# ViT block: patch embedding, long-convolution token mixing, expert-routed feed-forward network

A Trainium2 kernel in raw Bass, and a series of changes to it. Each change is traced through the code, then its result is given.

The kernel keeps all 197 tokens of 128 images in the SBUF tensor `H`, one image per partition. `stage_a` builds patch tokens and the filter `kpad`, and `stage_b` normalises and convolves along the tokens with skewed matmuls. `stage_c` works in two waves of 74 and 123 tokens: the scalar, tensor and vector engines compute gate logits and destinations, `ready[w]` announces them, and gpsimd scatters rows into the DRAM tensor `rows` sorted by expert. Then 105 tiles of 256 rows pass through load, normalise, transpose, two matmul layers in split fp16 and a scatter to `out`, using buffers laid over the wave 0 rows of `H`. The engines are ordered by explicit semaphores, with slots rotating by two or four.

## The inputs

The reference program's inputs, by name, type and shape:

~~~text
x: float32 [128, 3, 224, 224]
cls_tok: float32 [1, 1, 192]
L0_tok_W_proj: float32 [192, 768]
L0_tok_b_proj: float32 [192]
L0_attn_w1: float32 [16, 3]
L0_attn_b1: float32 [16]
L0_attn_w2: float32 [16, 16]
L0_attn_b2: float32 [16]
L0_attn_w3: float32 [192, 16]
L0_attn_b3: float32 [192]
L0_attn_freq: float32 [16]
L0_attn_deltas_abs: float32 [192]
L0_attn_bias: float32 [192]
L0_ffn_Wg: float32 [192, 4]
L0_ffn_bg: float32 [4]
L0_ffn_W1: float32 [4, 192, 768]
L0_ffn_b1: float32 [4, 768]
L0_ffn_W2: float32 [4, 768, 192]
L0_ffn_b2: float32 [4, 192]
~~~

## The kernel

This version passes the check below. Parts that the changes do not touch are left out, as marked.

~~~python
from contextlib import ExitStack
import math
import concourse.bass as bass
from concourse import mybir
P = 128
F32 = mybir.dt.float32
F16 = mybir.dt.float16
I32 = mybir.dt.int32
ALU = mybir.AluOpType
ACT = mybir.ActivationFunctionType
AX_X = mybir.AxisListType.X
B, IC, IMG = 128, 3, 224
PS = 16
G = IMG // PS
L = 1 + G * G
D = 192
E = 4
HID = 768
FO = 16
EPS = 1e-5
KC = IC * PS * PS // P
ROWS = 8
CHUNK = ROWS * IMG
HALF = G // 2
HT = HALF * P
CG = 4
NCG = D // CG
L1 = L - P
PADDED = P - 1 + L
SKEW_SLOTS = 4
ROW = 196
STAT0, STAT1, TOKEN = 192, 193, 194
TS = 256
NB = HID // P
WAVES = (74, 123)
TG = 4
PB = 2 * D // P
AHEAD = 6
WSCALE = 64.0
LOW = 64
NOWHERE = 1 << 20
MAGIC = 1.5 * 2.0 ** 23
WAVE_TILES = tuple((n * P + E * (TS - 1)) // TS for n in WAVES)
NT = sum(WAVE_TILES)
W1F = E * HID
W2F = E * NB * D
WF = 2 * W1F + W2F
SEND, SEND_FIRST = 4, 6
assert SEND_FIRST + SEND * WAVE_TILES[0] >= 2 * WAVE_TILES[1]
assert sum(WAVES) == L and WAVE_TILES[0] % 4 == 0 and TG % 2 == 0
def vit_block(nc, x, cls_tok, wprojT, b_proj, zT, trow, fw1T, fw2T, fw3T, fcols, f3cols,
              w_gate, b_gate, w1, b1c, w2, b2, ident_d, triu_d, tokno_d, padno_d, tileno_d, out):
    kpad = nc.dram_tensor("kpad", (D, PADDED), F32).ap()
    wsplit = nc.dram_tensor("wsplit", (P, 2 * WF), F16).ap()
    rows = nc.dram_tensor("rows", (NT * TS, ROW), F32).ap()
    out_rows = out.rearrange("b t c -> (b t) c")
    x_chunks = x.rearrange("b c (r y) w -> b c r (y w)", y=ROWS)
    with ExitStack() as whole:
        def sem(name):
            return whole.enter_context(nc.semaphore(name))
        def sb(stack, name, shape, dt=F32):
            return stack.enter_context(nc.sbuf_tensor(name, shape, dt))
        H = sb(whole, "H", [P, L, ROW])
# ... lines 64 to 70 left out
def stage_a(nc, sem, sb, H, Hflat, ident, x_chunks, cls_tok, wprojT, b_proj, zT, trow, fw1T, fw2T, fw3T,
            fcols, f3cols, w1, w2, ident_d, kpad, wsplit):
    with ExitStack() as st:
# ... lines 74 to 79 left out
        tp = [st.enter_context(nc.psum_tensor(f"tp{i}", [P, 1024], F32)) for i in range(2)]
        acc = st.enter_context(nc.psum_tensor("acc", [P, 8, 256], F32))
# ... lines 82 to 86 left out
        def stage(parts, n):
            v = Hflat[0:parts, at[0]:at[0] + n]
            at[0] += n
            return v
# ... lines 91 to 106 left out
 sem(s) for s in ("turned", "high", "low", "half_acc", "bn_done", "stats_done"))
# ... lines 108 to 114 left out
        @block.sync
        def _(sp):
            sp.dma_start(ident[:, :], ident_d).then_inc(consts_in, 16)
            for dst, src in ((z_s, zT), (t_s, trow.partition_broadcast(96)), (fw1_s, fw1T), (fw2_s, fw2T),
                             (fw3_s, fw3T), (fc, fcols), (f3[:, 0:6], f3cols)):
                sp.dma_start(dst, src).then_inc(consts_in, 16)
            sp.dma_start(bp[:, :], b_proj.partition_broadcast(P)).then_inc(consts_in, 16)
            sp.dma_start(wp_raw, wprojT.rearrange("(k p) e -> p k e", p=P)).then_inc(consts_in, 16)
            for k in range(KC):
                sp.dma_start(xr[:, k, :], x_chunks[:, k // 2, k % 2, :]).then_inc(chunk_in[k], 16)
            with sp.Fori(1, G) as gy:
                for k in range(KC):
                    for c in range(2):
                        sp.wait_ge(ordered[c], 2 * KC * gy - KC + k + 1)
                    sp.dma_start(xr[:, k, :], x_chunks[:, k // 2, bass.ds(2 * gy + k % 2, 1), :]
                                 .rearrange("b o w -> b (o w)")).then_inc(chunk_in[k], 16)
            sp.wait_ge(kpad_out, 16)
            sp.wait_ge(wsplit_out, 16)
        @block.scalar
        def _(act):
            act.dma_start(H[:, 0, 0:D], cls_tok.partition_broadcast(P)).then_inc(cls_in, 16)
            act.dma_start(w_raw[:, 0:W1F].rearrange("p (e h) -> p e h", e=E),
                          w1[:, 0:P, :].rearrange("e c h -> c e h")).then_inc(wraw_in, 16)
            for s in range(2):
                act.dma_start(w_raw[s * LOW:(s + 1) * LOW, W1F:2 * W1F].rearrange("p (e h) -> p e h", e=E),
                              w1[:, P:D, :].rearrange("e c h -> c e h")).then_inc(wraw_in, 16)
            act.dma_start(w_raw[:, 2 * W1F:WF].rearrange("p (k c) -> p k c", c=D),
                          w2.rearrange("e (k p) c -> p (e k) c", p=P)).then_inc(wraw_in, 16)
            act.wait_ge(consts_in, 16 * 10)
            act.activation(wp[:, 0, :, :], wp_raw, ACT.Copy, scale=WSCALE).then_inc(wsp_hi, 1)
            for n in range(2):
                act.wait_ge(f_dve, 7 * n + 7)
                act.activation(hid, ang, ACT.Sin).then_inc(f_act, 1)
            act.wait_ge(f_dve, 15)
            for h in range(2):
                act.activation(decay[:, h, :], t_s, ACT.Exp, scale=f3[:, 6 + h:7 + h]).then_inc(f_act, 1)
            act.wait_ge(wraw_in, 64)
            act.activation(w_hl[:, 0, :], w_raw, ACT.Copy, scale=WSCALE).then_inc(wsp_hi, 1)
            act.wait_ge(wsp_lo, 2)
            act.dma_start(wsplit, w_hl.rearrange("p h f -> p (h f)")).then_inc(wsplit_out, 16)
            def high_part(n, q):
                act.wait_ge(turned, q + 1)
                wait(act, half_acc, 2 * (q - 1))
                act.activation(xh[:, n % 2, :], tp[n % 2][:, 0:HT], ACT.Copy).then_inc(high, 1)
            def order(n, gy, q):
                act.wait_ge(chunk_in[n % KC], 16 * (gy + 1))
                wait(act, turned, q - 1)
                dst, src = patches(n, 0)
                act.activation(dst, src, ACT.Copy).then_inc(ordered[0], 1)
            order(0, 0, 0)
            order(1, 0, 1)
            for n in range(2 * KC):
                high_part(n, n)
                order((n + 2) % (2 * KC), (n + 2) // (2 * KC), n + 2)
            with act.Fori(1, G - 1) as gy:
                for n in range(2 * KC):
                    high_part(n, 2 * KC * gy + n)
                    order((n + 2) % (2 * KC), gy + (n + 2) // (2 * KC), 2 * KC * gy + n + 2)
            for n in range(2 * KC):
                high_part(n, 2 * KC * (G - 1) + n)
                if n + 2 < 2 * KC:
                    order(n + 2, G - 1, 2 * KC * (G - 1) + n + 2)
# ... lines 177 to 229 left out
        def _(dve):
# ... lines 231 to 237 left out
            dve.scalar_tensor_tensor(wp[:, 1, :, :], wp_raw, WSCALE, wp[:, 0, :, :], ALU.mult,
                                     ALU.subtract).then_inc(wsp_lo, 1)
            for n in range(2):
                dve.wait_ge(f_mm, n + 1)
# ... lines 242 to 262 left out
            dve.scalar_tensor_tensor(w_hl[:, 1, :], w_raw, WSCALE, w_hl[:, 0, :], ALU.mult,
                                     ALU.subtract).then_inc(wsp_lo, 1)
            def pairs(v):
                return v.rearrange("p t (h s) -> p t h s", h=2)[:, :, :, 1:3]
# ... lines 267 to 271 left out
            def low_part(n, q):
                dve.wait_ge(high, q + 1)
                dve.tensor_tensor(xl[:, n % 2, :], tp[n % 2][:, 0:HT], xh[:, n % 2, :], ALU.subtract).then_inc(low, 1)
            def tokens_out(hn, t0):
                for i0, i1, c in ((0, 4, 1), (4, HALF, 2)):
# ... lines 277 to 290 left out
            SHARE = (0, 2, 3, 5, 6, 7)
            def half_steps(half, hn, first=False, last=False):
                q0 = KC * hn
                for k in range(1, KC):
# ... lines 295 to 315 left out
        @block.gpsimd
        def _(pool):
            def order(n, gy, q):
                waits(pool, (consts_in, 16 * 10), (chunk_in[n % KC], 16 * (gy + 1)), (turned, q - 1))
                dst, src = patches(n, 1)
                pool.tensor_copy(dst, src).then_inc(ordered[1], 1)
            order(0, 0, 0)
            order(1, 0, 1)
            pool.wait_ge(f_dve, 20)
            pool.dma_start(kpad.rearrange("(h p) l -> p h l", h=2), kp).then_inc(kpad_out, 16)
            for n in range(2, 2 * KC):
                order(n, 0, n)
            with pool.Fori(1, G) as gy:
                for n in range(2 * KC):
                    order(n, gy, 2 * KC * gy + n)
            pool.wait_ge(kpad_out, 16)
def stage_b(nc, sem, sb, H, ident, kpad):
    with ExitStack() as st:
# ... lines 334 to 342 left out
        tp0 = st.enter_context(nc.psum_tensor("tp0b", [P, 2, 512], F32))
        tp1 = st.enter_context(nc.psum_tensor("tp1b", [L1, 2, 512], F32))
        yps = st.enter_context(nc.psum_tensor("yps", [P, 2, CG, 256], F32))
# ... lines 346 to 349 left out
        block = st.enter_context(nc.Block())
        def skew_dma(sp, g, s):
            src = kpad[bass.ds(CG * g, CG), 0:L]
            src = bass.AP(src.tensor, src.offset, [[1, P], [PADDED, CG], [1, L]])
            sp.dma_start(skew[:, s, :, :], src).then_inc(skew_in[s], 16)
        @block.sync
        def _(sp):
            for s in range(SKEW_SLOTS):
                skew_dma(sp, s, s)
            with sp.Fori(1, NCG // SKEW_SLOTS) as it:
                for s in range(SKEW_SLOTS):
                    g = it * SKEW_SLOTS + s
                    sp.wait_ge(conv, g - SKEW_SLOTS + 1)
                    skew_dma(sp, g, s)
        @block.vector
        def _(dve):
            n = [0]
            def step(ins):
                ins.then_inc(ln1, 1)
                n[0] += 1
                dve.wait_ge(ln1, n[0])
            m_even, s_even, m_odd, s_odd = (H[:, :, D + c] for c in range(4))
            step(dve.tensor_tensor(m1[:, :], m_even, m_odd, ALU.add))
            step(dve.tensor_scalar(m1[:, :], m1[:, :], 0.5, None, ALU.mult))
            step(dve.tensor_tensor(t1[:, :], m_even, m_odd, ALU.subtract))
            step(dve.scalar_tensor_tensor(t1[:, :], t1[:, :], 0.25 * D, t1[:, :], ALU.mult, ALU.mult))
            step(dve.tensor_tensor(v1[:, :], s_even, s_odd, ALU.add))
            step(dve.tensor_tensor(v1[:, :], v1[:, :], t1[:, :], ALU.add))
            step(dve.tensor_scalar(v1[:, :], v1[:, :], 1.0 / D, EPS, ALU.mult, ALU.add))
            dve.wait_ge(ln1_sqrt, 1)
            step(dve.reciprocal(rs[:, :], t1[:, :]))
            step(dve.tensor_tensor(t1[:, :], rs[:, :], rs[:, :], ALU.mult))
            step(dve.tensor_tensor(t1[:, :], t1[:, :], v1[:, :], ALU.mult))
            step(dve.tensor_scalar(t1[:, :], t1[:, :], -0.5, 1.5, ALU.mult, ALU.add))
            step(dve.tensor_tensor(rs[:, :], rs[:, :], t1[:, :], ALU.mult))
            def scale(g, s):
                dve.wait_ge(centred, g + 1)
                wait(dve, turned, g - 1)
                dve.tensor_tensor(u[:, s, :, ::-1], dif[:, s, :, :],
                                  rs[:, :].rearrange("p (o t) -> p o t", o=1).to_broadcast([P, CG, L]),
                                  ALU.mult).then_inc(normed, 1)
            def add(g, s):
                dve.wait_ge(conv, g + 1)
                h = Hc[:, bass.ds(CG * g, CG), :]
                dve.tensor_tensor(h, yps[:, s, :, 0:L], h, ALU.add).then_inc(added, 1)
            scale(0, 0)
            scale(1, 1)
            with dve.Fori(0, NCG // 2 - 1) as it:
                for s in range(2):
                    scale(2 * it + s + 2, s)
                    add(2 * it + s, s)
            for s in range(2):
                add(NCG - 2 + s, s)
            dve.wait_ge(added, NCG)
        @block.gpsimd
        def _(pool):
            pool.wait_ge(ln1, 2)
            def centre(g, s):
                wait(pool, normed, g - 1)
                pool.tensor_tensor(dif[:, s, :, :], Hc[:, bass.ds(CG * g, CG), :],
                                   m1[:, :].rearrange("p (o t) -> p o t", o=1).to_broadcast([P, CG, L]),
                                   ALU.subtract).then_inc(centred, 1)
            centre(0, 0)
            centre(1, 1)
            with pool.Fori(1, NCG // 2) as it:
                for s in range(2):
                    centre(2 * it + s, s)
        @block.scalar
        def _(act):
            act.wait_ge(ln1, 7)
            act.activation(t1[:, :], v1[:, :], ACT.Sqrt).then_inc(ln1_sqrt, 1)
            def evacuate(g, s):
                act.wait_ge(turned, g + 1)
                wait(act, conv, g - 1)
                act.activation(uT0[:, s, :], tp0[:, s, :], ACT.Copy).then_inc(evac0, 1)
                act.activation(uT1[:, s, :], tp1[:, s, :], ACT.Copy).then_inc(evac0, 1)
            evacuate(0, 0)
            evacuate(1, 1)
            with act.Fori(1, NCG // 2) as it:
                for s in range(2):
                    evacuate(2 * it + s, s)
        @block.tensor
        def _(pe):
            def turn(g, s):
                pe.wait_ge(normed, g + 1)
                wait(pe, evac0, 2 * (g - 1))
                for c in range(CG):
                    pe.transpose(tp0[:, s, c * P:(c + 1) * P], u[:, s, c, L1:L], ident[:, :])
                    mm = pe.transpose(tp1[:, s, c * P:(c + 1) * P], u[:, s, c, 0:L1], ident[:, :])
                mm.then_inc(turned, 1)
            def convolve(g, s, slot, uses):
                pe.wait_ge(evac0, 2 * g + 2)
                pe.wait_ge(skew_in[slot], 16 * uses)
                wait(pe, added, g - 1)
                for c in range(CG):
                    o = yps[:, s, c, :]
                    t = slice(c * P, (c + 1) * P)
                    pe.matmul(o[:, 0:L], uT0[:, s, t], skew[:, slot, c, :], start=(c % 2 == 0), stop=False,
                              skip_group_check=True)
                    mm = pe.matmul(o[:, P:L], uT1[:, s, t], skew[0:L1, slot, c, P - L1:P], start=False, stop=True,
                                   skip_group_check=True)
                mm.then_inc(conv, 1)
            turn(0, 0)
            turn(1, 1)
            for s in range(SKEW_SLOTS):
                convolve(s, s % 2, s, 1)
                turn(s + 2, s % 2)
            with pe.Fori(1, NCG // SKEW_SLOTS - 1) as it:
                for s in range(SKEW_SLOTS):
                    g = it * SKEW_SLOTS + s
                    convolve(g, s % 2, s, it + 1)
                    turn(g + 2, s % 2)
            for s in range(SKEW_SLOTS):
                g = NCG - SKEW_SLOTS + s
                convolve(g, s % 2, s, NCG // SKEW_SLOTS)
                if g + 2 < NCG:
                    turn(g + 2, s % 2)
GROUPS = tuple((n + TG - 1) // TG for n in WAVES)
def gate_groups(eng, w, group):
    g0, g1 = sum(GROUPS[:w]), sum(GROUPS[:w + 1])
    def tokens(g):
        return 0 if g >= g1 else TG if g < g1 - 1 else WAVES[w] - TG * (GROUPS[w] - 1)
# ... lines 472 to 477 left out
    for g in range(g0 + 2 + 2 * pairs, g1):
        group(g, g % 2, tokens(g), tokens(g + 1))
def tile_loop(eng, tile):
    for i in range(4):
        tile(i, i, 0, first=i == 0)
    with eng.Fori(1, NT // 4 - 1) as it:
        for r in range(4):
            tile(4 * it + r, r, it)
    for i in range(4 * (NT // 4 - 1), NT):
        tile(i, i % 4, i // 4, last=i == NT - 1)
def waits(eng, constant, *counts):
    counts = [(sem, value if isinstance(value, int) else eng.to_reg(value)) for sem, value in counts]
    eng.wait_ge(*constant)
    for sem, value in counts:
        wait(eng, sem, value)
def wait(eng, sem, value):
    if isinstance(value, int) and value <= 0:
        return
    eng.wait_ge(sem, value)
def stage_c(nc, sem, sb, H, Hflat, ident, w_gate, b_gate, b1c, b2, triu_d, tokno_d, padno_d, tileno_d,
            wsplit, rows, out_rows):
    with ExitStack() as st:
        w1s = sb(st, "w1s", [P, 2, 2 * W1F], F16)
        b1s = sb(st, "b1s", [P, E * NB])
        b2s = sb(st, "b2s", [P, E, D])
        dest = [sb(st, f"dest{w}", [P, n], I32) for w, n in enumerate(WAVES)]
        paddest = [sb(st, f"paddest{w}", [P, 8], I32) for w in range(2)]
        padrow = sb(st, "padrow", [P, ROW])
        experts = sb(st, "experts", [1, NT], I32)
        gate_stack = ExitStack()
        gs = gate_stack
        NW = max(P, *WAVES)
        wg_raw = sb(gs, "wg_raw", [P, PB, 2 * E])
        wg = sb(gs, "wg", [P, PB, 2, 2 * E], F16)
        bg = sb(gs, "bg", [P, E])
        triu = sb(gs, "triu", [P, P])
        ones = sb(gs, "ones", [P, NW])
        padno = sb(gs, "padno", [P, 8])
        padpos = sb(gs, "padpos", [P, 8])
        padt = sb(gs, "padt", [P, 8])
        tileno = sb(gs, "tileno", [1, NT])
        tilee = sb(gs, "tilee", [1, NT])
        tilet = sb(gs, "tilet", [1, NT])
        tokno = sb(gs, "tokno", [P, L], I32)
        bn = sb(gs, "bn2", [P, L, 6])
        v2 = sb(gs, "v2", [P, NW])
        t2 = sb(gs, "t2", [P, NW])
        xn4 = sb(gs, "xn4", [P, 2, TG, D])
        hTh = sb(gs, "hTh", [P, 2, TG // 2 * PB * P], F16)
        hTl = sb(gs, "hTl", [P, 2, TG // 2 * PB * P], F16)
        lg = (xn4[:, :, :, :].rearrange("p s i c -> p (s i c)")[:, 0:(NW + NW % 2) * E]
              .rearrange("p (t e) -> p t e", e=E))
        oh = sb(gs, "oh", [P, E, NW])
        pos = sb(gs, "pos", [P, E, NW])
        mx = sb(gs, "mx", [P, NW])
        cnt = sb(gs, "cnt", [P, 8 * E])
        gate_stack.close()
        w2s = sb(st, "w2s", [P, 2, W2F], F16)
        at = [0]
        def take(shape, dt=F32, parts=P):
            n = math.prod(shape) * (1 if dt != F16 else 2) // (1 if dt != F16 else 4)
            v = Hflat[0:parts, at[0]:at[0] + n]
            at[0] += n
            assert at[0] <= WAVES[0] * ROW
            if dt != F32:
                v = v.bitcast(dt)
            names = "abcd"[:len(shape)]
            return v.rearrange(f"p ({' '.join(names)}) -> p {' '.join(names)}", **dict(zip(names[1:], shape[1:])))
        xt = take([4, 2, ROW])
        xn = take([2, 2, D])
        xT = take([2, 2 * TS], F16)
        xTl = take([2, TS], F16)
        gel = take([NB, TS])
        gh = take([2, NB, TS], F16)
        gl = take([2, NB, TS], F16)
        z = take([2, 2, ROW])
        zi = [take([2]).bitcast(I32) for s in range(2)]
        ps = st.enter_context(nc.psum_tensor("cps", [P, 8, 512], F32))
        cc, w1_in, w2_in, sorted0, sorted1 = (sem(s) for s in ("c_consts", "w1_in", "w2_in", "sorted0", "sorted1"))
        g_bn, g_sqrt, g_norm, g_turn, g_high, g_low, g_logit, g_step, wg_high, wg_low = (
            sem(s) for s in ("g_bn", "g_sqrt", "g_norm", "g_turn", "g_high", "g_low", "g_logit",
                             "g_step", "wg_high", "wg_low"))
        ready = [sem(f"dest_ready{w}") for w in range(2)]
        oh_ready, cnt_ready, stats_ready = sem("oh_ready"), sem("cnt_ready"), sem("stats_ready")
        x_in = [sem(f"x_in{s}") for s in range(4)]
        scattered = [sem(f"scattered{s}") for s in range(2)]
        (xn_ready, xT_turned, xT_high, xT_low, g1_done, gel_done, gh_done, gs_done, y_done, z_done, o_done,
         zi_done) = (
            sem(s) for s in ("xn_ready", "xT_turned", "xT_high", "xT_low", "g1_done", "gel_done", "gh_done",
                             "gs_done", "y_done", "z_done", "o_done", "zi_done"))
        block = st.enter_context(nc.Block())
        def turned_tokens(s):
            return ps[:, 2 * s:2 * s + 2, :].rearrange("p a b -> p (a b)")[:, 0:TG // 2 * PB * P]
        def expert_of(eng, i):
            return eng.value_load(experts[0:1, bass.ds(i, 1)], min_val=0, max_val=E - 1)
        def x_rows(i):
            return rows[bass.ds(TS * i, TS), :].rearrange("(p j) c -> p (j c)", j=2)
        def send(pool, w, n0, n1):
            for n in range(n0, n1):
                t = n - WAVES[w]
                source, place = ((H[:, sum(WAVES[:w]) + n, :], dest[w][:, n:n + 1]) if t < 0 else
                                 (padrow[:, :], paddest[w][:, t:t + 1]))
                pool.indirect_dma_start(out=rows, out_offset=bass.IndirectOffsetOnAxis(ap=place, axis=0),
                                        in_=source, in_offset=None, bounds_check=NT * TS - 1,
                                        oob_is_err=False).then_inc((sorted0, sorted1)[w], 16)
        @block.sync
        def _(sp):
            for dst, src in ((wg_raw[:, :, :], w_gate),
                             (bg[:, :], b_gate.partition_broadcast(P)), (triu[:, :], triu_d),
                             (padno[:, :], padno_d), (tileno[:, :], tileno_d), (tokno[:, :], tokno_d),
                             (b1s[:, :], b1c),
                             (b2s[:, :, :].rearrange("p e c -> p (e c)"),
                              b2.rearrange("e c -> (e c)").partition_broadcast(P))):
                sp.dma_start(dst, src).then_inc(cc, 16)
            for h in range(2):
                sp.dma_start(w1s[:, h, :], wsplit[:, h * WF:h * WF + 2 * W1F]).then_inc(w1_in, 16)
            sp.wait_ge(ready[1], 1)
            for h in range(2):
                sp.dma_start(w2s[:, h, :], wsplit[:, h * WF + 2 * W1F:(h + 1) * WF]).then_inc(w2_in, 16)
            def load(i, s):
                wait(sp, xn_ready, i - 3)
                wait(sp, z_done, i - 3)
                sp.dma_start(xt[:, s, :, :].rearrange("p j c -> p (j c)"), x_rows(i)).then_inc(x_in[s], 16)
            n0 = WAVE_TILES[0]
            sp.wait_ge(sorted0, 16 * 2 * WAVE_TILES[0])
            for i in range(4):
                load(i, i)
            with sp.Fori(1, n0 // 4) as it:
                for s in range(4):
                    load(4 * it + s, s)
            sp.wait_ge(sorted1, 16 * 2 * WAVE_TILES[1])
            with sp.Fori(n0 // 4, NT // 4) as it:
                for s in range(4):
                    load(4 * it + s, s)
            for i in range(NT // 4 * 4, NT):
                load(i, i % 4)
        @block.vector
        def _(dve):
            n = [0]
            def step(ins):
                ins.then_inc(g_step, 1)
                n[0] += 1
                dve.wait_ge(g_step, n[0])
            dve.wait_ge(cc, 16 * 8)
            step(dve.memset(padrow[:, :], 0.0))
            step(dve.tensor_scalar(padrow[:, TOKEN:TOKEN + 1].bitcast(I32), padrow[:, 0:1], float(NOWHERE), None, ALU.add))
            step(dve.memset(ones[:, :], 1.0))
            step(dve.tensor_copy(H[:, :, TOKEN].bitcast(I32), tokno[:, :]))
            dve.wait_ge(wg_high, 1)
            dve.scalar_tensor_tensor(wg[:, :, 1, :], wg_raw[:, :, :], WSCALE, wg[:, :, 0, :], ALU.mult,
                                     ALU.subtract).then_inc(wg_low, 1)
            def stats(t):
                dve.bn_stats(bn[:, bass.ds(t, 1), :].rearrange("p o s -> p (o s)"),
                             H[:, bass.ds(t, 1), 0:D].rearrange("p o c -> p (o c)")).then_inc(g_bn, 1)
            with dve.Fori(0, WAVES[0] // 9) as it:
                for i in range(9):
                    stats(9 * it + i)
            for t in range(WAVES[0] // 9 * 9, WAVES[0]):
                stats(t)
            t0, tile0 = 0, 0
            for w, nw in enumerate(WAVES):
                nt = WAVE_TILES[w]
                dve.wait_ge(g_bn, t0 + nw)
                mean, var = H[:, t0:t0 + nw, STAT0], H[:, t0:t0 + nw, STAT1]
                v, t_, r = v2[:, 0:nw], t2[:, 0:nw], mx[:, 0:nw]
                m_even, s_even, m_odd, s_odd = (bn[:, t0:t0 + nw, c] for c in (1, 2, 4, 5))
                step(dve.tensor_tensor(t_, m_even, m_odd, ALU.subtract))
                step(dve.scalar_tensor_tensor(t_, t_, 0.25 * D, t_, ALU.mult, ALU.mult))
                step(dve.tensor_tensor(v, s_even, s_odd, ALU.add))
                step(dve.tensor_tensor(v, v, t_, ALU.add))
                step(dve.tensor_tensor(mean, m_even, m_odd, ALU.add))
                step(dve.tensor_scalar(mean, mean, 0.5, None, ALU.mult))
                dve.tensor_scalar(v, v, 1.0 / D, EPS, ALU.mult, ALU.add).then_inc(stats_ready, 1)
                dve.wait_ge(g_sqrt, w + 1)
                step(dve.reciprocal(r, t_))
                step(dve.tensor_tensor(t_, r, r, ALU.mult))
# ... lines 654 to 659 left out
                def group(g, s, k, ahead, w=w):
                    dve.wait_ge(g_high, g + 1)
                    wait(dve, g_logit, g - 1)
                    dve.tensor_tensor(hTl[:, s, :], turned_tokens(s), hTh[:, s, :], ALU.subtract).then_inc(g_low, 1)
                    if w == 0:
                        for i in range(AHEAD):
                            stats(AHEAD * g + WAVES[0] + i)
                gate_groups(dve, w, group)
                if w == 0:
                    for t in range(WAVES[0] + AHEAD * GROUPS[0], L):
                        stats(t)
                dve.wait_ge(g_logit, sum(GROUPS[:w + 1]))
                lw, np_ = lg[:, 0:nw, :], (nw + 1) // 2
                parts = (ps[:, 4:6, :].rearrange("p a b -> p (a b)")[:, 0:4 * E * np_]
# ... lines 674 to 698 left out
                step(dve.tensor_tensor(base, end, size, ALU.subtract))
                step(dve.tensor_tensor(gap, size, tot, ALU.subtract))
                step(dve.tensor_tensor_scan(pad_at, ones[:, 0:E], gap, 0.0, ALU.mult, ALU.add))
                pw = pos[:, :, 0:nw]
                step(dve.tensor_tensor(pw, pw, column[:, :, 0:nw], ALU.subtract))
                step(dve.tensor_tensor(pw, before[:, :, 0:nw], pw, ALU.add))
                step(dve.tensor_tensor(pw, pw, base.rearrange("p (e o) -> p e o", o=1).to_broadcast([P, E, nw]), ALU.add))
                step(dve.tensor_tensor(pw, pw, oh[:, :, 0:nw], ALU.mult))
                step(dve.tensor_reduce(v, pw.rearrange("p e t -> p t e"), AX_X, ALU.add))
                step(dve.tensor_scalar(dest[w][:, :], v, float(TS * tile0), None, ALU.add))
                step(dve.tensor_scalar(padpos[:, :], padno[:, :], tot[:, 0:1], None, ALU.add))
                for e in range(1, E):
                    step(dve.tensor_scalar(padt[:, :], padno[:, :], pad_at[:, e - 1:e], tot[:, e:e + 1], ALU.is_ge, ALU.mult))
                    step(dve.tensor_tensor(padpos[:, :], padpos[:, :], padt[:, :], ALU.add))
                step(dve.tensor_scalar(paddest[w][:, :], padpos[:, :], float(TS * tile0), None, ALU.add))
                te, tt, tn = (a[:, tile0:tile0 + nt] for a in (tilee, tilet, tileno))
                step(dve.tensor_scalar(te, tn, base[0:1, 1:2], None, ALU.is_ge))
                for e in range(2, E):
                    step(dve.tensor_scalar(tt, tn, base[0:1, e:e + 1], None, ALU.is_ge))
                    step(dve.tensor_tensor(te, te, tt, ALU.add))
                dve.tensor_copy(experts[:, tile0:tile0 + nt], te).then_inc(ready[w], 1)
                dve.wait_ge(ready[w], 1)
                t0 += nw
                tile0 += nt
            def split_x(i, s):
                dve.wait_ge(xT_high, i + 1)
                dve.tensor_tensor(xTl[:, s, :], ps[:, 7, 0:TS], xT[:, s, 0:TS], ALU.subtract).then_inc(xT_low, 1)
                dve.tensor_tensor(xT[0:LOW, s, TS:2 * TS], ps[LOW:P, 7, TS:2 * TS], xT[LOW:P, s, TS:2 * TS],
                                  ALU.subtract).then_inc(xT_low, 1)
            def split_h(i, s, b):
                dve.wait_ge(gel_done, NB * i + b + 2)
# ... lines 730 to 732 left out
                dve.tensor_tensor(gl[:, s, b:b + 2, :], gel[:, b:b + 2, :], gh[:, s, b:b + 2, :],
                                  ALU.subtract).then_inc(gs_done, 1)
            def output(i, s):
                dve.wait_ge(y_done, i + 1)
                dve.wait_ge(z_done, i + 1)
                dve.scalar_tensor_tensor(z[:, s, :, 0:D], ps[:, 5 + s, :].rearrange("p (j c) -> p j c", j=2)[:, :, 0:D],
                                         1 / WSCALE, z[:, s, :, 0:D], ALU.mult, ALU.add).then_inc(o_done, 1)
            def tile(i, r, it, first=False, last=False):
                split_h(i, r % 2, 0)
                split_h(i, r % 2, 2)
                if not last:
                    split_x(i + 1, (r + 1) % 2)
                split_h(i, r % 2, 4)
                if not first:
                    output(i - 1, (r + 1) % 2)
# ... lines 748 to 751 left out
        def _(act):
            act.wait_ge(cc, 16 * 8)
            act.activation(wg[:, :, 0, :], wg_raw[:, :, :], ACT.Copy, scale=WSCALE).then_inc(wg_high, 1)
            for w, nw in enumerate(WAVES):
                act.wait_ge(stats_ready, 2 * w + 1)
                act.activation(t2[:, 0:nw], v2[:, 0:nw], ACT.Sqrt).then_inc(g_sqrt, 1)
                act.wait_ge(stats_ready, 2 * w + 2)
                def normalise(g, s, k=TG, w=w):
                    wait(act, g_turn, g - 1)
                    tb = TG * (g - sum(GROUPS[:w])) + sum(WAVES[:w])
                    for i in range(k):
                        t = tb + i
                        row = H[:, bass.ds(t, 1), :].rearrange("p o c -> p (o c)")
                        act.activation(xn4[:, s, i, :], row[:, 0:D], ACT.Identity, bias=row[:, STAT1:STAT1 + 1],
                                       scale=row[:, STAT0:STAT0 + 1]).then_inc(g_norm, 1)
                def group(g, s, k, ahead):
                    if ahead:
                        normalise(g + 1, 1 - s, ahead)
                    act.wait_ge(g_turn, g + 1)
                    wait(act, g_logit, g - 1)
                    act.activation(hTh[:, s, :], turned_tokens(s), ACT.Copy).then_inc(g_high, 1)
                g0 = sum(GROUPS[:w])
                normalise(g0, g0 % 2)
                gate_groups(act, w, group)
            def norm_x(i, x_slot, s, uses):
                act.wait_ge(x_in[x_slot], 16 * uses)
                wait(act, xT_turned, i - 1)
                for j in range(2):
                    row = xt[:, x_slot, j, :]
                    a = act.activation(xn[:, s, j, :], row[:, 0:D], ACT.Identity, bias=row[:, STAT1:STAT1 + 1],
                                       scale=row[:, STAT0:STAT0 + 1])
                a.then_inc(xn_ready, 1)
            def high_x(i, s):
                act.wait_ge(xT_turned, i + 1)
                wait(act, g1_done, NB * (i - 1))
                act.activation(xT[:, s, :], ps[:, 7, :], ACT.Copy).then_inc(xT_high, 1)
            def gelu(i, b, r, ex):
                bank = (2 * r + b) % 4
                act.wait_ge(g1_done, NB * i + b + 1)
                wait(act, gs_done, NB // 2 * (i - 1) + b // 2 + 1)
                act.activation(gel[:, b, :], ps[:, bank, 0:TS], ACT.Gelu,
                               bias=b1s[:, bass.ds(NB * ex + b, 1)], scale=1 / WSCALE).then_inc(gel_done, 1)
            def tile(i, r, it, first=False, last=False):
                ex = expert_of(act, i)
                for b in range(NB):
                    gelu(i, b, r, ex)
                    if b == 2 and not last:
                        high_x(i + 1, (r + 1) % 2)
                    if b == 4 and not (isinstance(i, int) and i + 2 >= NT):
                        norm_x(i + 2, (r + 2) % 4, r % 2, it + (r + 2) // 4 + 1)
            act.wait_ge(ready[1], 1)
            norm_x(0, 0, 0, 1)
            norm_x(1, 1, 1, 1)
            high_x(0, 0)
            tile_loop(act, tile)
        @block.tensor
        def _(pe):
            pe.wait_ge(cc, 16 * 8)
            pe.wait_ge(wg_low, 1)
            for w, nw in enumerate(WAVES):
                def turn(g, s, k=TG, w=w):
                    pe.wait_ge(g_norm, TG * (g - sum(GROUPS[:w])) + sum(WAVES[:w]) + k)
                    wait(pe, g_high, g - 1)
                    wait(pe, g_low, g - 1)
                    for i in range((k + 1) // 2 * PB):
                        mm = pe.transpose(turned_tokens(s)[:, i * P:(i + 1) * P],
                                          xn4[:, s, :, :].rearrange("p i c -> p (i c)")[:, i * P:(i + 1) * P], ident[:, :])
                    mm.then_inc(g_turn, 1)
                def logits(g, s, k=TG, w=w):
                    pe.wait_ge(g_low, g + 1)
                    tb = TG * (g - sum(GROUPS[:w]))
                    psl = ps[:, 4:6, :].rearrange("p a b -> p (a b)")
                    for i in range((k + 1) // 2 * PB):
# ... lines 825 to 827 left out
                        mm = pe.matmul(psl[:, bass.ds(c, 2 * E)], hTl[:, s, blk], wg[:, n, 0, :],
                                       start=False, stop=(n == PB - 1), skip_group_check=True)
                    mm.then_inc(g_logit, 1)
                g0 = sum(GROUPS[:w])
                if w:
                    pe.wait_ge(ready[w - 1], 1)
                def group(g, s, k, ahead):
                    if ahead:
                        turn(g + 1, 1 - s, ahead)
                    logits(g, s, k)
# ... lines 838 to 845 left out
                mm.then_inc(cnt_ready, 1)
            pe.wait_ge(ready[1], 1)
            pe.wait_ge(w1_in, 32)
            def turn_x(i, s):
                pe.wait_ge(xn_ready, i + 1)
                wait(pe, xT_high, i)
                wait(pe, xT_low, 2 * i)
                for j in range(2):
                    pe.transpose(ps[:, 7, j * P:(j + 1) * P], xn[:, s, j, 0:P], ident[:, :])
                    mm = pe.transpose(ps[:, 7, TS + j * P:TS + (j + 1) * P], xn[:, s, j, LOW:D], ident[:, :])
                mm.then_inc(xT_turned, 1)
            def layer1(i, b, r, s, ex):
                bank = (2 * r + b) % 4
                if b == 0:
                    pe.wait_ge(xT_low, 2 * i + 2)
                wait(pe, gel_done, NB * i + b - 3)
                o = ps[:, bank, 0:TS]
                for n, (h, part, mov) in enumerate(((0, 0, xT[:, s, 0:TS]), (1, 0, xT[:, s, 0:TS]), (0, 0, xTl[:, s, :]),
                                                    (0, 1, xT[:, s, TS:2 * TS]), (1, 1, xT[:, s, TS:2 * TS]))):
                    mm = pe.matmul(o, w1s[:, h, bass.ds(ex * HID + part * W1F + b * P, P)], mov,
                                   start=(n == 0), stop=(n == 4))
                mm.then_inc(g1_done, 1)
            def layer2(i, b, s, ex):
                if b == 0:
                    wait(pe, o_done, i - 1)
                if b % 2 == 0:
                    pe.wait_ge(gs_done, NB // 2 * i + b // 2 + 1)
                for j in range(2):
                    t = slice(j * P, (j + 1) * P)
                    o = ps[:, 5 + s, j * TS:j * TS + D]
                    for n, (g, h) in enumerate(((gh, 0), (gh, 1), (gl, 0))):
                        mm = pe.matmul(o, g[:, s, b, t], w2s[:, h, bass.ds(ex * (NB * D) + b * D, D)],
                                       start=(b == 0 and j == 0 and n == 0), stop=(b == NB - 1 and n == 2),
                                       skip_group_check=True)
                if b == NB - 1:
                    mm.then_inc(y_done, 1)
            def tile(i, r, it, first=False, last=False):
                ex = expert_of(pe, i)
                prev = None if first else expert_of(pe, i - 1)
                for b in range(NB):
                    layer1(i, b, r, r % 2, ex)
                    if not first:
                        layer2(i - 1, b, (r + 1) % 2, prev)
                    if b == 2 and not last:
                        turn_x(i + 1, (r + 1) % 2)
            turn_x(0, 0)
            pe.wait_ge(w2_in, 32)
            tile_loop(pe, tile)
            prev = expert_of(pe, NT - 1)
            for b in range(NB):
                layer2(NT - 1, b, (NT - 1) % 2, prev)
        @block.gpsimd
        def _(pool):
            pool.wait_ge(ready[0], 1)
            send(pool, 0, 0, 2 * WAVE_TILES[0])
            def residual(i, x_slot, s, uses):
                ex = expert_of(pool, i)
                waits(pool, (ready[1], 1), (x_in[x_slot], 16 * uses), (scattered[s], uses_scatter(i, s)))
                bias = b2s[:, bass.ds(ex, 1), :].to_broadcast([P, 2, D])
                pool.tensor_copy(zi[s], xt[:, x_slot, :, TOKEN].bitcast(I32)).then_inc(zi_done, 1)
                pool.tensor_tensor(z[:, s, :, 0:D], xt[:, x_slot, :, 0:D], bias, ALU.add).then_inc(z_done, 1)
            def uses_scatter(i, s):
                return 32 * (i // 2) if isinstance(i, int) else 16 * (i - s)
            def store(i, s):
                waits(pool, (ready[1], 1), (o_done, i + 1), (zi_done, i + 1))
                for j in range(2):
                    pool.indirect_dma_start(out=out_rows, out_offset=bass.IndirectOffsetOnAxis(ap=zi[s][:, j:j + 1], axis=0),
                                            in_=z[:, s, j, 0:D], in_offset=None, bounds_check=B * L - 1,
                                            oob_is_err=False).then_inc(scattered[s], 16)
            def tile(i, r, it, first=False, last=False):
                residual(i, r, r % 2, it + 1)
                if not first:
                    store(i - 1, (r + 1) % 2)
            for i in range(WAVE_TILES[0]):
                tile(i, i % 4, i // 4, first=i == 0)
                send(pool, 1, *(min(SEND_FIRST + SEND * j, 2 * WAVE_TILES[1]) if j else 0 for j in (i, i + 1)))
            with pool.Fori(WAVE_TILES[0] // 4, NT // 4) as it:
                for r in range(4):
                    tile(4 * it + r, r, it)
            for i in range(NT // 4 * 4, NT):
                tile(i, i % 4, i // 4)
            store(NT - 1, (NT - 1) % 2)
            for s in range(2):
                pool.wait_ge(scattered[s], 32 * ((NT - s + 1) // 2))
def kernel(x, cls_tok, L0_tok_W_proj, L0_tok_b_proj, L0_attn_w1, L0_attn_b1, L0_attn_w2, L0_attn_b2, L0_attn_w3,
           L0_attn_b3, L0_attn_freq, L0_attn_deltas_abs, L0_attn_bias, L0_ffn_Wg, L0_ffn_bg, L0_ffn_W1, L0_ffn_b1,
# ... lines 932 to 935 left out
    def a(v):
        return np.ascontiguousarray(v)
# ... lines 938 to 962 left out
    args = {n: nc.dram_tensor(n, v.shape, mybir.dt.from_np(v.dtype), kind="ExternalInput").ap() for n, v in arrays.items()}
    out = nc.dram_tensor("out", (B, L, D), F32, kind="ExternalOutput").ap()
# ... lines 965 to 967 left out
~~~

## The check

Each version is built for the chip and then run in the instruction-level simulator with its race detector on. The run must end, and the outputs must be finite and agree with the reference within bounds. A version can fail by a data race (a PSUM bank conflict among them), a semaphore race, a deadlock, NaN or inf, wrong values, a read of memory that it has not written, or a refusal by the build. The simulator fills memory that was never written with NaN and refuses most reads of bytes that still belong to an earlier tile.

## Change 1, to the kernel above

~~~diff
--- before.py
+++ after.py
@@ -591,9 +591,6 @@
                 sp.dma_start(dst, src).then_inc(cc, 16)
             for h in range(2):
                 sp.dma_start(w1s[:, h, :], wsplit[:, h * WF:h * WF + 2 * W1F]).then_inc(w1_in, 16)
-            sp.wait_ge(ready[1], 1)
-            for h in range(2):
-                sp.dma_start(w2s[:, h, :], wsplit[:, h * WF + 2 * W1F:(h + 1) * WF]).then_inc(w2_in, 16)
             def load(i, s):
                 wait(sp, xn_ready, i - 3)
                 wait(sp, z_done, i - 3)
@@ -601,6 +598,10 @@
             n0 = WAVE_TILES[0]
             sp.wait_ge(sorted0, 16 * 2 * WAVE_TILES[0])
             for i in range(4):
+                if i == 3:
+                    sp.wait_ge(ready[1], 1)
+                    for h in range(2):
+                        sp.dma_start(w2s[:, h, :], wsplit[:, h * WF + 2 * W1F:(h + 1) * WF]).then_inc(w2_in, 16)
                 load(i, i)
             with sp.Fori(1, n0 // 4) as it:
                 for s in range(4):
~~~

The change moves the two `w2s` loads, with the `ready[1]` wait before them, from ahead of the `sorted0` wait to just before the load of tile 3. Two things are to be checked: whether every access to the `H` bytes under `xt` has ended once `sorted0` reaches its count, and whether the gate buffers that share bytes with `w2s` are out of use before its loads start.

`xt = take([4, 2, ROW])` covers the first 1568 elements of `Hflat`, the rows of tokens 0 to 7, all in wave 0. `send(pool, 0, 0, 2 * WAVE_TILES[0])` issues 80 DMAs of 16 increments each, and SP waits for 1280. The Trainium skill's page "DMA: Bandwidth & Descriptors" states that only the full count shows that the data landed; 1280 is every increment of all 80. Those sends follow `pool.wait_ge(ready[0], 1)`, which ends the gate work of wave 0, and wave 1 touches rows from token 74 up. Loads 0 to 2 therefore meet no open access.

`w2s` lies on bytes freed by `gate_stack.close()`. SP runs `sp.wait_ge(ready[1], 1)` directly before both loads. `ready[1]` rises on the last vector instruction of wave 1, behind the wait for `g_logit` at 19 + 31 = 50 groups, and the printed tile code afterwards uses no buffer of `gate_stack`. No printed producer of `ready[1]` waits for `x_in`, so SP passes, and the two loads bring `w2_in` to the 32 that the tensor engine awaits.

Verdict: it passes the check.

Result: the version passed the check.

## Change 2, to the kernel above

~~~diff
--- before.py
+++ after.py
@@ -503,7 +503,7 @@
         dest = [sb(st, f"dest{w}", [P, n], I32) for w, n in enumerate(WAVES)]
         paddest = [sb(st, f"paddest{w}", [P, 8], I32) for w in range(2)]
         padrow = sb(st, "padrow", [P, ROW])
-        experts = sb(st, "experts", [1, NT], I32)
+        codes = sb(st, "codes", [1, NT // 4 + 1], I32)
         gate_stack = ExitStack()
         gs = gate_stack
         NW = max(P, *WAVES)
@@ -516,7 +516,7 @@
         padpos = sb(gs, "padpos", [P, 8])
         padt = sb(gs, "padt", [P, 8])
         tileno = sb(gs, "tileno", [1, NT])
-        tilee = sb(gs, "tilee", [1, NT])
+        tilee = sb(gs, "tilee", [1, 4 * (NT // 4 + 2)])
         tilet = sb(gs, "tilet", [1, NT])
         tokno = sb(gs, "tokno", [P, L], I32)
         bn = sb(gs, "bn2", [P, L, 6])
@@ -568,8 +568,13 @@
         block = st.enter_context(nc.Block())
         def turned_tokens(s):
             return ps[:, 2 * s:2 * s + 2, :].rearrange("p a b -> p (a b)")[:, 0:TG // 2 * PB * P]
-        def expert_of(eng, i):
-            return eng.value_load(experts[0:1, bass.ds(i, 1)], min_val=0, max_val=E - 1)
+        def expert_reader(eng):
+            code = [None]
+            def expert(r, k):
+                if r == 0:
+                    code[0] = eng.value_load(codes[0:1, bass.ds(k, 1)], min_val=0, max_val=E ** 5 - 1)
+                return (code[0] >> (2 * r + 2)) & (E - 1)
+            return expert
         def x_rows(i):
             return rows[bass.ds(TS * i, TS), :].rearrange("(p j) c -> p (j c)", j=2)
         def send(pool, w, n0, n1):
@@ -622,6 +627,7 @@
             step(dve.memset(padrow[:, :], 0.0))
             step(dve.tensor_scalar(padrow[:, TOKEN:TOKEN + 1].bitcast(I32), padrow[:, 0:1], float(NOWHERE), None, ALU.add))
             step(dve.memset(ones[:, :], 1.0))
+            step(dve.memset(tilee[:, :], 0.0))
             step(dve.tensor_copy(H[:, :, TOKEN].bitcast(I32), tokno[:, :]))
             dve.wait_ge(wg_high, 1)
             dve.scalar_tensor_tensor(wg[:, :, 1, :], wg_raw[:, :, :], WSCALE, wg[:, :, 0, :], ALU.mult,
@@ -710,13 +716,20 @@
                 for e in range(1, E):
                     step(dve.tensor_scalar(padt[:, :], padno[:, :], pad_at[:, e - 1:e], tot[:, e:e + 1], ALU.is_ge, ALU.mult))
                     step(dve.tensor_tensor(padpos[:, :], padpos[:, :], padt[:, :], ALU.add))
-                step(dve.tensor_scalar(paddest[w][:, :], padpos[:, :], float(TS * tile0), None, ALU.add))
-                te, tt, tn = (a[:, tile0:tile0 + nt] for a in (tilee, tilet, tileno))
+                te, tt, tn = tilee[:, 1 + tile0:1 + tile0 + nt], tilet[:, tile0:tile0 + nt], tileno[:, tile0:tile0 + nt]
                 step(dve.tensor_scalar(te, tn, base[0:1, 1:2], None, ALU.is_ge))
                 for e in range(2, E):
                     step(dve.tensor_scalar(tt, tn, base[0:1, e:e + 1], None, ALU.is_ge))
                     step(dve.tensor_tensor(te, te, tt, ALU.add))
-                dve.tensor_copy(experts[:, tile0:tile0 + nt], te).then_inc(ready[w], 1)
+                if w == 1:
+                    code = tilet[:, 0:NT // 4 + 1]
+                    by4 = tilee[:, :].rearrange("p (k r) -> p k r", r=4)
+                    step(dve.tensor_copy(code, by4[:, 0:NT // 4 + 1, 0]))
+                    for r in range(1, 5):
+                        step(dve.scalar_tensor_tensor(code, by4[:, r // 4:r // 4 + NT // 4 + 1, r % 4], float(E ** r), code,
+                                                      ALU.mult, ALU.add))
+                    step(dve.tensor_copy(codes[:, :], code))
+                dve.tensor_scalar(paddest[w][:, :], padpos[:, :], float(TS * tile0), None, ALU.add).then_inc(ready[w], 1)
                 dve.wait_ge(ready[w], 1)
                 t0 += nw
                 tile0 += nt
@@ -791,8 +804,9 @@
                 wait(act, gs_done, NB // 2 * (i - 1) + b // 2 + 1)
                 act.activation(gel[:, b, :], ps[:, bank, 0:TS], ACT.Gelu,
                                bias=b1s[:, bass.ds(NB * ex + b, 1)], scale=1 / WSCALE).then_inc(gel_done, 1)
+            expert = expert_reader(act)
             def tile(i, r, it, first=False, last=False):
-                ex = expert_of(act, i)
+                ex = expert(r, it)
                 for b in range(NB):
                     gelu(i, b, r, ex)
                     if b == 2 and not last:
@@ -879,9 +893,10 @@
                                        skip_group_check=True)
                 if b == NB - 1:
                     mm.then_inc(y_done, 1)
+            expert = expert_reader(pe)
             def tile(i, r, it, first=False, last=False):
-                ex = expert_of(pe, i)
-                prev = None if first else expert_of(pe, i - 1)
+                ex = expert(r, it)
+                prev = None if first else expert(r - 1, it)
                 for b in range(NB):
                     layer1(i, b, r, r % 2, ex)
                     if not first:
@@ -891,15 +906,16 @@
             turn_x(0, 0)
             pe.wait_ge(w2_in, 32)
             tile_loop(pe, tile)
-            prev = expert_of(pe, NT - 1)
+            prev = expert((NT - 1) % 4, NT // 4)
             for b in range(NB):
                 layer2(NT - 1, b, (NT - 1) % 2, prev)
         @block.gpsimd
         def _(pool):
             pool.wait_ge(ready[0], 1)
             send(pool, 0, 0, 2 * WAVE_TILES[0])
+            expert = expert_reader(pool)
             def residual(i, x_slot, s, uses):
-                ex = expert_of(pool, i)
+                ex = expert(x_slot, uses - 1)
                 waits(pool, (ready[1], 1), (x_in[x_slot], 16 * uses), (scattered[s], uses_scatter(i, s)))
                 bias = b2s[:, bass.ds(ex, 1), :].to_broadcast([P, 2, D])
                 pool.tensor_copy(zi[s], xt[:, x_slot, :, TOKEN].bitcast(I32)).then_inc(zi_done, 1)
~~~

The change packs five tile experts into each word of `codes`, which the activation, tensor and gpsimd engines load in place of reading `experts`. Two things are to be checked: whether each word holds tile `4*k + r` at bit `2*r + 2` and the preceding tile at bit 0, and whether every engine's `value_load` of `codes` follows the write that `ready[1]` announces.

Wave 0 fills `tilee` at positions 1 to 40 and wave 1 at 41 to 105; position 0 and positions 106 to 111 keep the zero of the new memset. The five terms of `code` put `tilee[4*k + r]` at bit `2*r`, which is tile `4*k + r - 1`. Tile `4*k + r` thus stands at bit `2*r + 2` and the preceding tile at bit 0. The furthest slice takes rows 1 to 27 of the 28 in `by4`. The packing is right.

`codes` has one writer, `step(dve.tensor_copy(codes[:, :], code))`, inside `if w == 1:`, ahead of the increment of `ready[1]`. The scalar and tensor engines wait for `ready[1]` before `tile_loop`. Gpsimd waits for `ready[0]`, runs `send`, and enters `residual(0, 0, 0, 1)`. Its first line, `ex = expert(x_slot, uses - 1)`, is `expert(0, 0)` and loads word 0 of `codes`; `waits(pool, (ready[1], 1), ...)` stands one line later. `ready[0]` closes wave 0, in which the writing branch is not taken. The load has no write ordered before it and reads bytes still belonging to an earlier tensor.

Verdict: it reads memory that it has not written, or goes out of bounds.

Result: the version read memory that it had not written, or went out of bounds.

~~~text
RuntimeError: Attempt to read data for sbuf tensor codes (id: 32) accessed memory that's potentially conflicting with
  - skew (line 62, 
~~~

## Change 3, to the kernel above

~~~diff
--- before.py
+++ after.py
@@ -503,7 +503,7 @@
         dest = [sb(st, f"dest{w}", [P, n], I32) for w, n in enumerate(WAVES)]
         paddest = [sb(st, f"paddest{w}", [P, 8], I32) for w in range(2)]
         padrow = sb(st, "padrow", [P, ROW])
-        experts = sb(st, "experts", [1, NT], I32)
+        codes = sb(st, "codes", [1, NT // 4 + 1], I32)
         gate_stack = ExitStack()
         gs = gate_stack
         NW = max(P, *WAVES)
@@ -516,7 +516,7 @@
         padpos = sb(gs, "padpos", [P, 8])
         padt = sb(gs, "padt", [P, 8])
         tileno = sb(gs, "tileno", [1, NT])
-        tilee = sb(gs, "tilee", [1, NT])
+        tilee = sb(gs, "tilee", [1, 4 * (NT // 4 + 2)])
         tilet = sb(gs, "tilet", [1, NT])
         tokno = sb(gs, "tokno", [P, L], I32)
         bn = sb(gs, "bn2", [P, L, 6])
@@ -568,8 +568,13 @@
         block = st.enter_context(nc.Block())
         def turned_tokens(s):
             return ps[:, 2 * s:2 * s + 2, :].rearrange("p a b -> p (a b)")[:, 0:TG // 2 * PB * P]
-        def expert_of(eng, i):
-            return eng.value_load(experts[0:1, bass.ds(i, 1)], min_val=0, max_val=E - 1)
+        def expert_reader(eng):
+            code = [None]
+            def expert(r, k):
+                if r == 0:
+                    code[0] = eng.value_load(codes[0:1, bass.ds(k, 1)], min_val=0, max_val=E ** 5 - 1)
+                return (code[0] >> (2 * r + 2)) & (E - 1)
+            return expert
         def x_rows(i):
             return rows[bass.ds(TS * i, TS), :].rearrange("(p j) c -> p (j c)", j=2)
         def send(pool, w, n0, n1):
@@ -622,6 +627,7 @@
             step(dve.memset(padrow[:, :], 0.0))
             step(dve.tensor_scalar(padrow[:, TOKEN:TOKEN + 1].bitcast(I32), padrow[:, 0:1], float(NOWHERE), None, ALU.add))
             step(dve.memset(ones[:, :], 1.0))
+            step(dve.memset(tilee[:, :], 0.0))
             step(dve.tensor_copy(H[:, :, TOKEN].bitcast(I32), tokno[:, :]))
             dve.wait_ge(wg_high, 1)
             dve.scalar_tensor_tensor(wg[:, :, 1, :], wg_raw[:, :, :], WSCALE, wg[:, :, 0, :], ALU.mult,
@@ -710,13 +716,20 @@
                 for e in range(1, E):
                     step(dve.tensor_scalar(padt[:, :], padno[:, :], pad_at[:, e - 1:e], tot[:, e:e + 1], ALU.is_ge, ALU.mult))
                     step(dve.tensor_tensor(padpos[:, :], padpos[:, :], padt[:, :], ALU.add))
-                step(dve.tensor_scalar(paddest[w][:, :], padpos[:, :], float(TS * tile0), None, ALU.add))
-                te, tt, tn = (a[:, tile0:tile0 + nt] for a in (tilee, tilet, tileno))
+                te, tt, tn = tilee[:, 1 + tile0:1 + tile0 + nt], tilet[:, tile0:tile0 + nt], tileno[:, tile0:tile0 + nt]
                 step(dve.tensor_scalar(te, tn, base[0:1, 1:2], None, ALU.is_ge))
                 for e in range(2, E):
                     step(dve.tensor_scalar(tt, tn, base[0:1, e:e + 1], None, ALU.is_ge))
                     step(dve.tensor_tensor(te, te, tt, ALU.add))
-                dve.tensor_copy(experts[:, tile0:tile0 + nt], te).then_inc(ready[w], 1)
+                if w == 1:
+                    code = tilet[:, 0:NT // 4 + 1]
+                    by4 = tilee[:, :].rearrange("p (k r) -> p k r", r=4)
+                    step(dve.tensor_copy(code, by4[:, 0:NT // 4 + 1, 0]))
+                    for r in range(1, 5):
+                        step(dve.scalar_tensor_tensor(code, by4[:, r // 4:r // 4 + NT // 4 + 1, r % 4], float(E ** r), code,
+                                                      ALU.mult, ALU.add))
+                    step(dve.tensor_copy(codes[:, :], code))
+                dve.tensor_scalar(paddest[w][:, :], padpos[:, :], float(TS * tile0), None, ALU.add).then_inc(ready[w], 1)
                 dve.wait_ge(ready[w], 1)
                 t0 += nw
                 tile0 += nt
@@ -791,8 +804,9 @@
                 wait(act, gs_done, NB // 2 * (i - 1) + b // 2 + 1)
                 act.activation(gel[:, b, :], ps[:, bank, 0:TS], ACT.Gelu,
                                bias=b1s[:, bass.ds(NB * ex + b, 1)], scale=1 / WSCALE).then_inc(gel_done, 1)
+            expert = expert_reader(act)
             def tile(i, r, it, first=False, last=False):
-                ex = expert_of(act, i)
+                ex = expert(r, it)
                 for b in range(NB):
                     gelu(i, b, r, ex)
                     if b == 2 and not last:
@@ -879,9 +893,10 @@
                                        skip_group_check=True)
                 if b == NB - 1:
                     mm.then_inc(y_done, 1)
+            expert = expert_reader(pe)
             def tile(i, r, it, first=False, last=False):
-                ex = expert_of(pe, i)
-                prev = None if first else expert_of(pe, i - 1)
+                ex = expert(r, it)
+                prev = None if first else expert(r - 1, it)
                 for b in range(NB):
                     layer1(i, b, r, r % 2, ex)
                     if not first:
@@ -891,15 +906,17 @@
             turn_x(0, 0)
             pe.wait_ge(w2_in, 32)
             tile_loop(pe, tile)
-            prev = expert_of(pe, NT - 1)
+            prev = expert((NT - 1) % 4, NT // 4)
             for b in range(NB):
                 layer2(NT - 1, b, (NT - 1) % 2, prev)
         @block.gpsimd
         def _(pool):
             pool.wait_ge(ready[0], 1)
             send(pool, 0, 0, 2 * WAVE_TILES[0])
+            pool.wait_ge(ready[1], 1)
+            expert = expert_reader(pool)
             def residual(i, x_slot, s, uses):
-                ex = expert_of(pool, i)
+                ex = expert(x_slot, uses - 1)
                 waits(pool, (ready[1], 1), (x_in[x_slot], 16 * uses), (scattered[s], uses_scatter(i, s)))
                 bias = b2s[:, bass.ds(ex, 1), :].to_broadcast([P, 2, D])
                 pool.tensor_copy(zi[s], xt[:, x_slot, :, TOKEN].bitcast(I32)).then_inc(zi_done, 1)
~~~

The change packs tile experts into words of `codes`, and makes gpsimd wait for `ready[1]` after its first `send`. Two things are to be checked: whether every `value_load` of `codes` follows `ready[1]` without that wait blocking its own producer, and whether the shifts in `expert`, including `r - 1` at `r == 0`, select the intended tile.

`codes` is written by `step(dve.tensor_copy(codes[:, :], code))`, and that step waits on `g_step` before the `paddest` instruction raises `ready[1]`. The scalar and tensor engines wait for `ready[1]` ahead of `tile_loop`; gpsimd now waits for it ahead of its first `expert(0, 0)`. The 80 sends of wave 0 are issued before that wait. What gpsimd still has to raise, `sorted1`, `zi_done`, `z_done` and `scattered`, is awaited in the printed code only by SP's loads, by the vector engine's `output` after both waves, and by gpsimd. The producer of `ready[1]` therefore does not depend on the waiting engine.

Tile `t` sits at position `t + 1` of `tilee`, so word `k` holds tile `4*k + r` at bit `2*r + 2` and tile `4*k - 1` at bit 0. In `tile`, `ex = expert(r, it)` runs first and reloads at `r == 0`; `expert(-1, it)` then shifts that fresh word by 0 and gets tile `4*it - 1`. Tile 104 is `r = 0` of word 26, the last of 27, and the closing `expert((NT - 1) % 4, NT // 4)` reloads that word. Each index selects its own tile.

Verdict: it passes the check.

Result: the version passed the check.

## Change 4, to the kernel above

~~~diff
--- before.py
+++ after.py
@@ -881,13 +881,15 @@
                     mm.then_inc(y_done, 1)
             def tile(i, r, it, first=False, last=False):
                 ex = expert_of(pe, i)
-                prev = None if first else expert_of(pe, i - 1)
+                prev = None if first else carried[0] if r else expert_of(pe, i - 1)
+                carried[0] = ex
                 for b in range(NB):
                     layer1(i, b, r, r % 2, ex)
                     if not first:
                         layer2(i - 1, b, (r + 1) % 2, prev)
                     if b == 2 and not last:
                         turn_x(i + 1, (r + 1) % 2)
+            carried = [None]
             turn_x(0, 0)
             pe.wait_ge(w2_in, 32)
             tile_loop(pe, tile)
~~~

The change lets the tensor engine's `tile` reuse the previous tile's expert through `carried` when `r` is nonzero, instead of loading it again. Two things are to be checked: whether `carried[0]` is always the expert of tile `i - 1` from the same loop iteration when `r` is nonzero, and whether that value survives the next `expert_of` until `layer2` has used it.

`tile_loop` calls `tile` in order: tiles 0 to 3 with `r` equal to `i`, a `Fori(1, 25)` body with `r` from 0 to 3, and tiles 100 to 104 with `r` of 0, 1, 2, 3, 0. Each call ends its lookup with `carried[0] = ex`. For `r` of 1 to 3 the preceding call is tile `i - 1`, traced in the same loop body or the same straight-line part. At `r == 0`, where the preceding call may belong to another iteration, `expert_of(pe, i - 1)` loads afresh, and `first` gives `None`. `carried = [None]` is bound before `tile_loop` runs.

`ex` is the value returned by its own `value_load`, and no printed line assigns to that value again. The passing kernel already keeps `ex` from one call live across the second call for `prev` and uses both over all six blocks. Inside a tile there are still just two experts in use, `ex` for `layer1` and `prev` for `layer2`. The words in `experts` do not change either: the two waves have written them all by `ready[1]`, which the tensor engine awaits before its first tile.

Verdict: it passes the check.

Result: the version passed the check.

## Change 5, to the kernel above

~~~diff
--- before.py
+++ after.py
@@ -795,13 +795,13 @@
                 ex = expert_of(act, i)
                 for b in range(NB):
                     gelu(i, b, r, ex)
-                    if b == 2 and not last:
+                    if b == 1 and not last:
                         high_x(i + 1, (r + 1) % 2)
                     if b == 4 and not (isinstance(i, int) and i + 2 >= NT):
                         norm_x(i + 2, (r + 2) % 4, r % 2, it + (r + 2) // 4 + 1)
-            act.wait_ge(ready[1], 1)
             norm_x(0, 0, 0, 1)
             norm_x(1, 1, 1, 1)
+            act.wait_ge(ready[1], 1)
             high_x(0, 0)
             tile_loop(act, tile)
         @block.tensor
~~~

The change calls `high_x` after the second `gelu` of a tile instead of the third, and puts the first two `norm_x` calls ahead of the `ready[1]` wait. Two things are to be checked: whether `turn_x(i + 1)` can raise `xT_turned` without any later `gelu` of tile `i`, and whether the `x_in` waits alone order those `norm_x` calls after all earlier users of the bytes under `xn`.

After `gelu(i, 1)` the scalar engine stops in `high_x(i + 1)` until `xT_turned` reaches `i + 2`. Ahead of `turn_x(i + 1)` the tensor engine runs blocks 0 to 2 of tile `i`. `layer1(i, 2)` waits for `gel_done` at `6*i - 1`, and the 6 gelus of each earlier tile already give `6*i`. `layer2(i - 1, 2)` needs `gs_done` at `3*i - 1`, fed by `split_h` on gelus of tile `i - 1`, and `layer2(i - 1, 0)` needs `o_done` at `i - 2`, reached in the vector engine's tile `i - 2`. `turn_x(i + 1)` itself needs `xn_ready` at `i + 2`, raised by the `norm_x` in tile `i - 1` or the prologue, and `high_x(i)` with its split. No gelu of tile `i` is required. Overwriting `xT` stays guarded by `wait(act, g1_done, NB * (i - 1))`.

`xn` occupies elements 1568 to 2335 of `Hflat`, tokens 8 to 11 of wave 0. `norm_x` waits for 16 on `x_in`, raised by loads that SP issues after both `ready[1]` and the full 1280 of `sorted0`. Every gate access and every send of those rows thus precedes the write. `ready[1]` needs nothing from the scalar engine beyond its finished wave loop, and the `experts` reads remain behind the moved wait.

Verdict: it passes the check.

Result: the version passed the check.
